# A change to a kernel

A Trainium2 kernel in raw Bass for eight cores. Each change is traced through the code before it is run; then its result is given, and at the end why.

## The inputs

From the reference program:

~~~python
kernel_name = 'mk_seq_postln_d1_jaxref_2048_e02376'
def setup_inputs(seed: int = 0):
    np.random.seed(seed)
    _w = jnp.asarray
    def _L0_attn_setup():
        import jax, jax.numpy as jnp
        import numpy as np
        D_MODEL = 2048
        NUM_HEADS = 16
        HEAD_DIM = D_MODEL // NUM_HEADS
        LAYER_IDX = 0
        NUM_LAYERS = 13
        REINIT_LAMBDA = 0.8
        def _heads(t, B, S):
            return t.reshape(B, S, NUM_HEADS, HEAD_DIM).transpose(0, 2, 1, 3)
        key = jax.random.key(seed)
        ks = jax.random.split(key, 8)
        B, S = (2, 2048)
        x = jax.random.normal(ks[0], (B, S, D_MODEL), dtype=jnp.float32)
        init = 1.0 / np.sqrt(D_MODEL)
        def w(k):
            return jax.random.uniform(k, (D_MODEL, D_MODEL), dtype=jnp.float32, minval=-init, maxval=init)
        lam_init = REINIT_LAMBDA * ((LAYER_IDX + 1) / NUM_LAYERS)
        return {'x': x, 'q1_w': w(ks[1]), 'k1_w': w(ks[2]), 'q2_w': w(ks[3]), 'k2_w': w(ks[4]), 'v_w': w(ks[5]), 'o_w': w(ks[6]), 'lambda_param': jnp.full((NUM_HEADS,), lam_init, dtype=jnp.float32)}
    _L0_attn_in = _L0_attn_setup()
    def _L0_ffn_setup():
        import jax, jax.numpy as jnp
        import numpy as np
        EPS = 1e-07
        def per_token_quant_int8(x, eps=EPS):
            absmax = jnp.max(jnp.abs(x), axis=-1, keepdims=True)
            scale = jnp.maximum(absmax, eps) / 127.0
            q = jnp.clip(jnp.round(x / scale), -128, 127).astype(jnp.int8)
            return (q, scale)
        key = jax.random.key(seed)
        k1, k2, k3, k4 = jax.random.split(key, 4)
        B, S, IN, OUT = (4, 4096, 2048, 2048)
        x = jax.random.normal(k1, (B, S, IN), dtype=jnp.float32)
        weight = jax.random.randint(k2, (OUT, IN), -127, 128, dtype=jnp.int32).astype(jnp.int8)
        w_scale = jax.random.uniform(k3, (OUT, 1), dtype=jnp.float32) * 0.01 + 0.0001
        bias = jax.random.normal(k4, (OUT,), dtype=jnp.float32)
        return {'x': x, 'weight': weight, 'w_scale': w_scale, 'bias': bias}
    _L0_ffn_in = _L0_ffn_setup()
    _d = {
        "L0_attn_x": _L0_attn_in["x"],
        "L0_attn_q1_w": _L0_attn_in["q1_w"],
        "L0_attn_k1_w": _L0_attn_in["k1_w"],
        "L0_attn_q2_w": _L0_attn_in["q2_w"],
        "L0_attn_k2_w": _L0_attn_in["k2_w"],
        "L0_attn_v_w": _L0_attn_in["v_w"],
        "L0_attn_o_w": _L0_attn_in["o_w"],
        "L0_attn_lambda_param": _L0_attn_in["lambda_param"],
        "L0_ffn_weight": _L0_ffn_in["weight"],
        "L0_ffn_w_scale": _L0_ffn_in["w_scale"],
        "L0_ffn_bias": _L0_ffn_in["bias"],
    }
    _x0 = _d["L0_attn_x"]
    _d["L0_attn_x"] = jax.random.normal(jax.random.fold_in(jax.random.key(seed), 1), (8, 2048, 2048), dtype=_x0.dtype)
    del _x0
    return _d
~~~

## The kernel

This version passes the check below. Parts that the changes do not touch are left out, as marked.

~~~python
from contextlib import ExitStack
import numpy as np
import concourse.bass as bass
import concourse.mybir as mybir
from concourse.bass_utils import run_bass_kernel_spmd
F32 = mybir.dt.float32
BF16 = mybir.dt.bfloat16
F16 = mybir.dt.float16
I8 = mybir.dt.int8
AX = mybir.AxisListType.X
OP = mybir.AluOpType
AF = mybir.ActivationFunctionType
D = 2048
S = 2048
H = 16
NC_ = 16
NT = 16
NB = 4
NM = 5
GPH = NB * NM
NSTEP = H * NT
WSLOTS = 7
PVLAG = 8
NPC = 4
PCH = NC_ // NPC
NPRE = 3
HC = H - 1
FILL = (0, 8, 8, 8, 3, 12, 12, 12, 3, 8, 12, 12, 3, 12, 12, 12)
TB_MAJOR = (0, H - 1)
INV_SQRT_HD = 1.0 / np.sqrt(128.0)
MAGIC = 12582912.0
LN_EPS = 1e-5
Q_EPS = 1e-7
INV_D = 1.0 / 2048.0
INV127 = 1.0 / 127.0
def group_of(h, grp):
    if h in TB_MAJOR:
        return grp // NM, grp % NM
    return grp % NB, grp // NB
def group_at(h, tb, m):
    return GPH * h + (tb * NM + m if h in TB_MAJOR else m * NB + tb)
def fill_units():
    units, g = [], 0
    for i in range(NPRE):
        for qr in range(4):
            units.append([(i, qr, g, c) for c in range(HC if i == 0 else H)])
            g += 1
    head = units[0][:12] + units[1][:12] + units[0][12:] + units[1][12:]
    return head + [u for grp in units[2:] for u in grp]
FUNITS = fill_units()
NFG = 4 * NPRE
FREST = sum(FILL)
FMID = (FREST + len(FUNITS)) // 2
def first_moment(i):
    if i <= NPRE:
        return i + 1
    return 6 if i == NPRE + 1 else 2 * i - 1
def first_col(i):
    return 4 if 1 <= i < NPRE else 0
def last_moment(i):
    if i < 2:
        return 5 + 2 * i
    return min(2 * i + 4, i + NT + 1)
def fill_span(qt):
    return sum(FILL[:qt]), sum(FILL[:qt + 1])
def fill_groups(lo, hi):
    return [u[2] for u in FUNITS[lo:hi] if u[3] == (HC if u[0] == 0 else H) - 1]
def build_program():
    nc = bass.Bass("TRN2", target_bir_lowering=False)
    xt_d = nc.dram_tensor("xT", [NB, 128, NC_ * 512], F32, kind="ExternalInput").ap()
    x_d = nc.dram_tensor("x", [NT, 4, 128, 512], F32, kind="ExternalInput").ap()
    w_d = nc.dram_tensor("wqkv", [H * NM, NPC, 128, PCH * 128], F32, kind="ExternalInput").ap()
    wo_d = nc.dram_tensor("wo", [NC_, 4, 128, 512], F32, kind="ExternalInput").ap()
    wf_d = nc.dram_tensor("wffn", [NC_, 4, 128, 512], I8, kind="ExternalInput").ap()
    wob_d = nc.dram_tensor("wob", [NC_, 4, 128, 512], BF16).ap()
    wsb_d = nc.dram_tensor("wsb", [128, D], F32, kind="ExternalInput").ap()
    bb_d = nc.dram_tensor("bb", [128, D], F32, kind="ExternalInput").ap()
    lam_d = nc.dram_tensor("lam", [128, H], F32, kind="ExternalInput").ap()
    out_d = nc.dram_tensor("out", [S, D], F32, kind="ExternalOutput").ap()
    osc_d = nc.dram_tensor("osc", [NT, HC, 128, 128], BF16).ap()
    with ExitStack() as top:
        E = top.enter_context
        def sems(*names):
            return [E(nc.semaphore(n)) for n in names]
# ... lines 85 to 87 left out
        sPJ, sEV, sS, sEXP, sST, sD, sPV, sOE, sVT = sems(
            "sPJ", "sEV", "sS", "sEXP", "sST", "sD", "sPV", "sOE", "sVT")
# ... lines 90 to 95 left out
        sOC = [sOC0, sOC1]
        sPU, sPX, sOF0, sOF1 = sems("sPU", "sPX", "sOF0", "sOF1")
        sOF = [sOF0, sOF1]
        sXI = sems("sXI0", "sXI1", "sXI2", "sXI3")
        sXJ = sems("sXJ0", "sXJ1", "sXJ2", "sXJ3")
        sOS = sems("sOS0", "sOS1", "sOS2", "sOS3")
        sTQ = sems("sTQ0", "sTQ1")
        sA, sF, sZ, sSQ, sQ, sZ2, sVC, sNF, sNL, sRN, sGC, sFE = sems(
            "sA", "sF", "sZ", "sSQ", "sQ", "sZ2", "sVC", "sNF", "sNL", "sRN", "sGC", "sFE")
        scale_all = E(nc.sbuf_tensor("scale_all", [128, NT], F32))
        o15 = E(nc.sbuf_tensor("o15", [128, S], BF16))
        xw = E(nc.sbuf_tensor("xw", [128, NC_ * S], BF16))
        psS = [E(nc.psum_tensor("psS0", [128, 1024], F32)), E(nc.psum_tensor("psS1", [128, 1024], F32))]
        psP = E(nc.psum_tensor("psP", [128, 1024], F32))
        psO = E(nc.psum_tensor("psO", [128, 1024], F32))
        blk = E(nc.Block())
        with ExitStack() as pc:
            C = pc.enter_context
            xr = [C(nc.sbuf_tensor(f"xr{i}", [128, D], F32)) for i in range(2)]
            oc = C(nc.sbuf_tensor("oc", [128, 2 * HC * 128], BF16))
            xr.append(C(nc.sbuf_tensor("xr2", [128, D], F32)))
            wf = C(nc.sbuf_tensor("wf", [128, NC_ * D], BF16))
            xr.append(C(nc.sbuf_tensor("xr3", [128, D], F32)))
            wsb = C(nc.sbuf_tensor("wsb_sb", [128, D], F32))
            bb = C(nc.sbuf_tensor("bb_sb", [128, D], F32))
            qb = C(nc.sbuf_tensor("qb", [128, D], BF16))
            tf = C(nc.sbuf_tensor("tf", [128, 1024], F32))
            qt_ = [C(nc.sbuf_tensor("qT0", [128, NC_, 128], BF16))]
            f16 = C(nc.sbuf_tensor("f16", [128, 1024], F16))
            qt_.append(C(nc.sbuf_tensor("qT1", [128, NC_, 128], BF16)))
            dump = C(nc.sbuf_tensor("dump", [128, 1024], BF16))
            st = C(nc.sbuf_tensor("st", [128, 16], F32))
            stp = C(nc.sbuf_tensor("stp", [128, 4 * NPRE], F32))
            mv = C(nc.sbuf_tensor("mv", [128, 4], F32))
            lv = C(nc.sbuf_tensor("lv", [128, 16], F32))
        with ExitStack() as pa:
            A = pa.enter_context
            wr = A(nc.sbuf_tensor("wr", [128, WSLOTS * 2048], BF16))
            qk = [A(nc.sbuf_tensor("qk0", [128, 4 * S], BF16))]
            vt = A(nc.sbuf_tensor("vt", [128, 2 * S], BF16))
            vv = [A(nc.sbuf_tensor("vv0", [128, NT, 128], BF16))]
            p1 = A(nc.sbuf_tensor("p1", [128, 4 * S], BF16))
            p2 = A(nc.sbuf_tensor("p2", [128, 3 * S], BF16))
            dt = [A(nc.sbuf_tensor("dt0", [128, NT, 512], BF16)), A(nc.sbuf_tensor("dt1", [128, NT, 512], BF16))]
            qk.append(A(nc.sbuf_tensor("qk1", [128, 4 * S], BF16)))
            vv.append(A(nc.sbuf_tensor("vv1", [128, NT, 128], BF16)))
            ot = A(nc.sbuf_tensor("ot", [128, 1024], BF16))
            lam_sb = A(nc.sbuf_tensor("lam_sb", [128, H], F32))
            neglam = A(nc.sbuf_tensor("neglam", [128, H], F32))
            acc = A(nc.sbuf_tensor("acc", [128, 16], F32))
            ss = A(nc.sbuf_tensor("ss", [128, 4], F32))
            rr = A(nc.sbuf_tensor("rr", [128, 4], F32))
            gg = A(nc.sbuf_tensor("gg", [128, 2], F32))
            def add_fill(ve, g):
                i, qr = g // 4, g % 4
                ve.wait_ge(sPU, g + 1)
                if qr == 0:
                    ve.wait_ge(sXI[i], 16)
                z = xr[i][:, qr * 512:(qr + 1) * 512]
                ve.scalar_tensor_tensor(z, psP[:, (g % 2) * 512:(g % 2) * 512 + 512], 1.0, z, OP.mult, OP.add,
                                        accum_out=stp[:, g:g + 1]).then_inc(sPX, 1)
            banks = [psP[:, 0:512], psP[:, 512:1024], psO[:, 0:512], psO[:, 512:1024],
                     psS[0][:, 0:512], psS[0][:, 512:1024], psS[1][:, 0:512], psS[1][:, 512:1024]]
            def vturned(h):
                return 16 * (NB + h)
            def wcount(i):
                return 16 * (i // WSLOTS + (0 if i % WSLOTS < NM else 1))
            def dest(h, tb, m):
                if m == 0:
                    return vt[:, (h % 2) * S + tb * 512:(h % 2) * S + (tb + 1) * 512]
                return qk[h % 2][:, (m - 1) * S + tb * 512:(m - 1) * S + (tb + 1) * 512]
            @blk.gpsimd
            def _(g):
                def wload(i):
                    g.dma_start(
                        out=wr[:, (i % WSLOTS) * 2048:(i % WSLOTS + 1) * 2048].rearrange("p (q t) -> p q t", q=NPC),
                        in_=w_d[i].rearrange("q p t -> p q t")).then_inc(sW[i % WSLOTS], 16)
                def xpiece(tb, p):
                    w = PCH * 512
                    g.dma_start(out=xw[:, tb * 8192 + p * w:tb * 8192 + (p + 1) * w],
                                in_=xt_d[tb][:, p * w:(p + 1) * w]).then_inc(sX[tb][p], 16)
                def wpiece(i, p):
                    w = PCH * 128
                    g.dma_start(out=wr[:, i * 2048 + p * w:i * 2048 + (p + 1) * w],
                                in_=w_d[i, p]).then_inc(sX[0][p], 16)
                for n in range(NB * NPC):
                    tb, p = n // NPC, n % NPC
                    if tb >= 1:
                        ob, op = (n - 3) // NPC, (n - 3) % NPC
                        g.wait_ge(sX[ob][op], 16 * (NM + 1) if ob == 0 else 16)
                    xpiece(tb, p)
                    if tb == 0:
                        for i in range(NM):
                            wpiece(i, p)
                wload(5)
                wload(6)
                for i in range(WSLOTS, H * NM):
                    old = i - WSLOTS
                    freed = group_at(old // NM, NB - 1, old % NM) + 1
                    g.wait_ge(sPJ, max(freed, GPH + 2 * old) if old < 2 * WSLOTS else freed)
                    if wcount(i) > 16:
                        g.wait_ge(sW[i % WSLOTS], wcount(i) - 16)
                    wload(i)
                    if i % 4 == 0 and i >= 16:
                        g.dma_start(out=wob_d[i // 4 - 4], in_=wo_d[i // 4 - 4]).then_inc(sWC, 16)
            @blk.sync
            def _(sy):
                sy.dma_start(out=lam_sb[:], in_=lam_d).then_inc(sLAM, 16)
                def vtrans(h, tb, n):
                    sy.wait_ge(sEV, group_at(h, tb + n - 1, 0) + 1)
                    if tb == 0:
                        if h >= 2:
                            sy.wait_ge(sPV, NB * (h - 1))
                        if h >= 1:
                            sy.wait_ge(sVT, vturned(h - 1))
                    sy.dma_start_transpose(out=vv[h % 2][:, 4 * tb:4 * (tb + n), :],
                                           in_=vt[:, (h % 2) * S + tb * 512:(h % 2) * S + (tb + n) * 512]
                                           ).then_inc(sVT, 16)
                def dtrans(s):
                    b, j = s // 4, s % 4
                    sy.wait_ge(sD, s + 1)
                    if b >= 1:
                        sy.wait_ge(sDT[j], 16 * b)
                    if b >= 2:
                        sy.wait_ge(sPV, b - 1)
                    sy.dma_start_transpose(
                        out=dt[b % 2][:, :, j * 128:(j + 1) * 128],
                        in_=p1[:, j * S:(j + 1) * S]).then_inc(sDT[j], 16)
                def owrite(b):
                    h, qb = b // 4, b % 4
                    sy.wait_ge(sOE, b + 1)
                    if b >= 2:
                        sy.wait_ge(sOW[b % 2], 16 * (b // 2))
                    sy.dma_start(
                        out=osc_d[qb * 4:qb * 4 + 4, h].rearrange("j p t -> p j t"),
                        in_=ot[:, (b % 2) * 512:(b % 2) * 512 + 512].rearrange("p (j t) -> p j t", j=4),
                    ).then_inc(sOW[b % 2], 16)
                def vstep(h):
                    return max((group_at(h, NB - 1, 0) - GPH * h + 1) * NC_ // 20, PVLAG - 3)
                for tb in range(NB):
                    vtrans(0, tb, 1)
                for s in range(NSTEP):
                    dtrans(s)
                    if s // NT + 1 < H and s % NT == vstep(s // NT + 1):
                        vtrans(s // NT + 1, 0, NB)
                    if s % 4 == 3 and s >= PVLAG + 1 and (s - PVLAG - 1) // 4 < NB * HC:
                        owrite((s - PVLAG - 1) // 4)
            @blk.tensor
            def _(te):
                def proj_first(tb, p, m):
                    g = tb * NM + m
                    if m == 0:
                        if tb == 0 and p == 0:
                            te.wait_ge(sX[0][1], 16 * (NM + 1))
                        te.wait_ge(sX[tb][p], 16 * (NM + 1) if tb == 0 else 16)
                    if p == 0 and g >= 8:
                        te.wait_ge(sEV, g - 7)
# ... lines 253 to 256 left out
                    if p == NPC - 1:
                        mm.then_inc(sPJ, 1)
                def proj(h, u):
                    grp, c = u // NC_, u % NC_
# ... lines 261 to 273 left out
                def score(s, j):
# ... lines 275 to 282 left out
                    for n in range(2):
                        k0 = (2 * a + 1) * S + half * 1024 + n * 512
                        mm = te.matmul(psS[k % 2][:, n * 512:(n + 1) * 512], q,
                                       qk[h % 2][:, k0:k0 + 512], start=True, stop=True)
                    mm.then_inc(sS, 1)
                def pv(b, kt):
                    h = b // 4
                    if kt == 0:
                        for j in range(4):
                            te.wait_ge(sDT[j], 16 * (b + 1))
                        te.wait_ge(sVT, vturned(h))
                        if b >= 2:
                            te.wait_ge(sOE, b - 1)
# ... lines 296 to 298 left out
                    if kt == NT - 1:
                        mm.then_inc(sPV, 1)
                for tb in range(NB):
                    for p in range(NPC):
                        for m in range(NM):
                            proj_first(tb, p, m)
                def fill(n):
                    i, qr, g, c = FUNITS[n]
                    if c == 0:
                        if g % 4 == 0:
                            te.wait_ge(sOF[i % 2], 16 * (i // 2 + 1))
                        te.wait_ge(sEV, GPH * H)
                        if g >= 2:
                            te.wait_ge(sPX, g - 1)
                    if g == 0 and c % 4 == 0:
                        te.wait_ge(sWO[c // 4], 64)
                    if c == HC:
                        te.wait_ge(sOE, NB * HC + 1)
                        lhs = o15[:, i * 128:(i + 1) * 128]
                    else:
                        lhs = oc[:, (i % 2) * HC * 128 + c * 128:(i % 2) * HC * 128 + (c + 1) * 128]
                    last = c == (HC if i == 0 else H) - 1
                    mm = te.matmul(psP[:, (g % 2) * 512:(g % 2) * 512 + 512], lhs,
                                   xw[:, c * D + qr * 512:c * D + (qr + 1) * 512], start=(c == 0), stop=last)
# ... lines 323 to 342 left out
                for half in range(2):
                    te.wait_ge(sEXP, 4 * NSTEP - 1 + half)
                    te.wait_ge(sOE, NB * HC + 1)
                    for n in range(2):
                        mm = te.matmul(psS[half][:, n * 512:(n + 1) * 512], o15[:, 0:128],
                                       xw[:, HC * D + half * 1024 + n * 512:HC * D + half * 1024 + (n + 1) * 512],
                                       start=True, stop=True)
                    mm.then_inc(sA, 1)
                for u in range(FMID, len(FUNITS)):
                    fill(u)
# ... lines 353 to 355 left out
            def _(sc):
                def oevac(b):
                    sc.wait_ge(sPV, b + 1)
                    if 2 <= b < NB * HC:
                        sc.wait_ge(sOW[b % 2], 16 * (b // 2))
                    sc.copy(ot[:, (b % 2) * 512:(b % 2) * 512 + 512] if b < NB * HC
                            else o15[:, (b % NB) * 512:(b % NB) * 512 + 512],
                            psO[:, (b % 2) * 512:(b % 2) * 512 + 512]).then_inc(sOE, 1)
                for s in range(NSTEP):
                    for j in range(4):
                        k = 4 * s + j
                        a, half = j // 2, j % 2
                        if j == 0 and s >= 4:
                            sc.wait_ge(sDT[s % 4], 16 * (s // 4))
                        if j == 2 and s >= 3:
                            sc.wait_ge(sD, s - 2)
                        sc.wait_ge(sS, k + 1)
                        base = (s % 4) * S if a == 0 else (s % 3) * S
                        out = (p1 if a == 0 else p2)[:, base + half * 1024:base + half * 1024 + 1024]
                        sc.activation(out, psS[k % 2][:], AF.Exp, scale=INV_SQRT_HD,
                                      accum_out=acc[:, (s % 4) * 4 + j:(s % 4) * 4 + j + 1]).then_inc(sEXP, 1)
                        if j == 1 and s >= PVLAG + 1 and (s - PVLAG - 1) % 4 == 0:
                            oevac((s - PVLAG - 1) // 4)
            @blk.vector
            def _(ve):
                def evac(g):
# ... lines 382 to 384 left out
                    if tb == 0 and m == 0 and h >= 2:
                        ve.wait_ge(sVT, vturned(h - 2))
                    src = banks[g % 8] if h == 0 else psP[:, (g % 2) * 512:(g % 2) * 512 + 512]
                    ve.tensor_copy(dest(h, tb, m), src).then_inc(sEV, 1)
                def combine(s):
                    h, r = s // NT, s % 2
                    a4 = (s % 4) * 4
                    pa_, pb_ = p1[:, (s % 4) * S:(s % 4 + 1) * S], p2[:, (s % 3) * S:(s % 3 + 1) * S]
                    ve.wait_ge(sEXP, 4 * s + 4)
                    ve.tensor_tensor(ss[:, 2 * r:2 * r + 2], acc[:, a4:a4 + 4:2], acc[:, a4 + 1:a4 + 4:2],
                                     OP.add).then_inc(sST, 1)
                    ve.wait_ge(sST, 4 * s + 1)
                    ve.reciprocal(rr[:, 2 * r:2 * r + 2], ss[:, 2 * r:2 * r + 2]).then_inc(sST, 1)
                    ve.wait_ge(sST, 4 * s + 2)
                    ve.tensor_scalar(gg[:, r:r + 1], rr[:, 2 * r + 1:2 * r + 2], neglam[:, h:h + 1], None,
                                     OP.mult).then_inc(sST, 1)
                    ve.tensor_scalar(pa_, pa_, rr[:, 2 * r:2 * r + 1], None, OP.mult).then_inc(sST, 1)
                    ve.wait_ge(sST, 4 * s + 4)
                    ve.scalar_tensor_tensor(pa_, pb_, gg[:, r:r + 1], pa_, OP.mult, OP.add).then_inc(sD, 1)
                ve.wait_ge(sLAM, 16)
                ve.tensor_scalar(neglam[:], lam_sb[:], -1.0, None, OP.mult)
# ... lines 406 to 417 left out
                combine(NSTEP - 1)
                for g in fill_groups(FREST, FMID):
                    add_fill(ve, g)
        psA = psS
        psF = [[psP, psO], psS]
        @blk.gpsimd
        def _(g):
            def woload(c):
                g.wait_ge(sPJ, group_at(H - 1, c // 4, NM - 1) + 1)
                g.dma_start(out=xw[:, c * D:(c + 1) * D].rearrange("p (q t) -> p q t", q=4),
                            in_=wob_d[c].rearrange("q p t -> p q t")).then_inc(sWO[c // 4], 16)
            def ocfirst(i):
                b = NB * (HC - 1) + i // 4
                g.wait_ge(sOW[b % 2], 16 * (b // 2 + 1))
                if i >= 2:
                    g.wait_ge(sPU, 4 * (i - 1))
                    g.wait_ge(sOF[i % 2], 16 * (i // 2))
                g.dma_start(
                    out=oc[:, (i % 2) * HC * 128:(i % 2 + 1) * HC * 128].rearrange("p (h t) -> p h t", h=HC),
                    in_=osc_d[i].rearrange("h p t -> p h t")).then_inc(sOF[i % 2], 16)
            def xload(i):
                g.dma_start(out=xr[i % 4][:].rearrange("p (q t) -> p q t", q=4),
                            in_=x_d[i].rearrange("q p t -> p q t")).then_inc(sXI[i % 4], 16)
            def wfload(c):
                g.dma_start(out=wf[:, c * D:(c + 1) * D].rearrange("p (q t) -> p q t", q=4),
                            in_=wf_d[c].rearrange("q p t -> p q t")).then_inc(sWF[c // 4], 16)
            def at_step(qt):
                g.wait_ge(sS, 4 * (NT * HC + qt))
            g.wait_ge(sWC, 16 * NC_)
            for c in range(8):
                woload(c)
            ocfirst(0)
            for c in range(8, NC_):
                woload(c)
            xload(0)
            at_step(4)
            ocfirst(1)
            xload(1)
            ocfirst(2)
            at_step(8)
            xload(2)
            g.wait_ge(sVT, 16 * (NB + H - 1))
            g.wait_ge(sPV, NB * HC)
            for c in range(6):
                at_step(9 + c)
                wfload(c)
            ocfirst(3)
            g.wait_ge(sPV, NB * H - 1)
            for c in range(14, 16):
                wfload(c)
            g.wait_ge(sD, NSTEP)
            for c in range(11, 14):
                wfload(c)
            gn = [0]
            def tick(inst):
                gn[0] += 1
                inst.then_inc(sGC, 1)
                g.wait_ge(sGC, gn[0])
            def moments(n, scol, col):
                g.wait_ge(sSQ, 2 * n)
                m, e = mv[:, 0:1], mv[:, 1:2]
                var, r0, t = (lv[:, col + j:col + j + 1] for j in range(3))
                r, nb = lv[:, col + 4:col + 5], lv[:, col + 5:col + 6]
                tick(g.tensor_tensor(mv[:, 2:4], st[:, scol:scol + 2], st[:, scol + 2:scol + 4], OP.add))
                tick(g.tensor_scalar(mv[:, 0:2], mv[:, 2:4], INV_D, None, OP.mult))
                tick(g.tensor_tensor(t, m, m, OP.mult))
                tick(g.tensor_tensor(t, e, t, OP.subtract))
                tick(g.tensor_scalar(var, t, LN_EPS, None, OP.add))
                tick(g.tensor_tensor(r0, var, lv[:, 15:16], OP.pow))
                tick(g.tensor_tensor(t, r0, r0, OP.mult))
                tick(g.tensor_tensor(t, t, var, OP.mult))
                tick(g.tensor_scalar(t, t, -0.5, 1.5, OP.mult, OP.add))
                tick(g.tensor_tensor(r, r0, t, OP.mult))
                tick(g.tensor_tensor(t, m, r, OP.mult))
                g.tensor_scalar(nb, t, -1.0, None, OP.mult).then_inc(sRN, 1)
            def first(i):
                if 1 <= i < NPRE:
                    g.wait_ge(sPX, 4 * i + 4)
                    tick(g.tensor_tensor(st[:, 4:8:2], stp[:, 4 * i:4 * i + 2], stp[:, 4 * i + 2:4 * i + 4], OP.add))
                moments(first_moment(i), first_col(i), 0)
            tick(g.memset(lv[:, 15:16], -0.5))
            first(0)
            for j in range(4):
# ... lines 501 to 503 left out
            first(1)
            first(2)
            first(3)
            for i in range(NT):
                moments(last_moment(i), 8 + 4 * (i % 2), 8)
                if i == 0:
                    first(4)
                if 2 <= i < NT - 3:
                    first(i + 3)
        @blk.sync
        def _(sy):
            def ocload(i):
                if i == 4:
                    sy.wait_ge(sPU, NFG)
                else:
                    sy.wait_ge(sA, 2 * (i - 3))
                if i >= 6:
                    sy.wait_ge(sOC[i % 2], 16 * (i // 2 - 2))
                sy.dma_start(
                    out=oc[:, (i % 2) * HC * 128:(i % 2 + 1) * HC * 128].rearrange("p (h t) -> p h t", h=HC),
                    in_=osc_d[i].rearrange("h p t -> p h t")).then_inc(sOC[i % 2], 16)
            def qtrans(i):
                sy.wait_ge(sQ, 2 * (i + 1))
                if i >= 2:
                    sy.wait_ge(sF, 2 * (i - 1))
                    sy.wait_ge(sTQ[i % 2], 16 * (i // 2))
                sy.dma_start_transpose(out=qt_[i % 2][:], in_=qb[:]).then_inc(sTQ[i % 2], 16)
            def xload(i):
                sy.wait_ge(sOS[i % 4], 32 * (i // 4))
                sy.dma_start(out=xr[i % 4][:].rearrange("p (q t) -> p q t", q=4),
                             in_=x_d[i].rearrange("q p t -> p q t")).then_inc(sXJ[i % 4], 16)
            def store(i):
                for half in range(2):
                    sy.wait_ge(sNL, 2 * i + half + 1)
                    sy.dma_start(out=out_d[i * 128:(i + 1) * 128, half * 1024:(half + 1) * 1024],
                                 in_=xr[i % 4][:, half * 1024:(half + 1) * 1024]).then_inc(sOS[i % 4], 16)
            sy.wait_ge(sOW[0], 16 * NB * HC // 2)
            sy.wait_ge(sOW[1], 16 * NB * HC // 2)
            ocload(4)
            sy.wait_ge(sPV, NB * H)
            sy.dma_start(out=xr[3][:].rearrange("p (q t) -> p q t", q=4),
                         in_=x_d[3].rearrange("q p t -> p q t")).then_inc(sXJ[3], 16)
# ... lines 546 to 560 left out
        def _(te):
            def outproj(i):
                if i == NPRE:
                    te.wait_ge(sOF[i % 2], 16 * (i // 2 + 1))
                else:
                    te.wait_ge(sOC[i % 2], 16 * (i // 2 - 1))
                te.wait_ge(sOE, NB * HC + 1 + i // 4)
                for half in range(2):
                    te.wait_ge(sZ, 2 * (i - NPRE) + half + 1)
                    for c in range(NC_):
                        lhs = (o15[:, i * 128:(i + 1) * 128] if c == HC else
                               oc[:, (i % 2) * HC * 128 + c * 128:(i % 2) * HC * 128 + (c + 1) * 128])
                        for n in range(2):
                            mm = te.matmul(
                                psA[half][:, n * 512:(n + 1) * 512], lhs,
                                xw[:, c * D + half * 1024 + n * 512:c * D + half * 1024 + (n + 1) * 512],
                                start=(c == 0), stop=(c == NC_ - 1))
                    mm.then_inc(sA, 1)
            def ffn(i):
                te.wait_ge(sTQ[i % 2], 16 * (i // 2 + 1))
                for half in range(2):
                    if i == 0:
                        te.wait_ge(sPX, NFG)
                        te.wait_ge(sOE, NB * H)
                    elif i == NT - 2:
                        te.wait_ge(sZ, 2 * (NT - NPRE + 1))
                    elif i == NT - 1:
                        te.wait_ge(sFE, 2 * (i - 2) + half + 1)
                    else:
                        te.wait_ge(sFE, 2 * (i - 1) + half + 1)
                    for c in range(NC_):
                        if i == 0 and half == 0 and c % 4 == 0:
                            te.wait_ge(sWF[c // 4], 64)
                        for n in range(2):
                            mm = te.matmul(
                                psF[i == NT - 2][half][:, n * 512:(n + 1) * 512],
                                qt_[i % 2][:, c, :],
                                wf[:, c * D + half * 1024 + n * 512:c * D + half * 1024 + (n + 1) * 512],
                                start=(c == 0), stop=(c == NC_ - 1))
                    mm.then_inc(sF, 1)
            outproj(NPRE)
            for i in range(NT):
                ffn(i)
                if i == 0:
                    outproj(NPRE + 1)
                if i >= 2 and i + NPRE < NT:
                    outproj(i + NPRE)
        @blk.scalar
        def _(sc):
            nsq = [0]
            def squares(i, half, col):
                nsq[0] += 1
                if nsq[0] >= 2:
                    sc.wait_ge(sSQ, nsq[0] - 1)
                sc.activation(dump[:], xr[i % 4][:, half * 1024:(half + 1) * 1024], AF.Square,
                              accum_out=st[:, col + 2 * half + 1:col + 2 * half + 2]).then_inc(sSQ, 1)
            def normalise(i, n, col, sem):
                sc.wait_ge(sRN, n)
                for half in range(2):
                    y = xr[i % 4][:, half * 1024:(half + 1) * 1024]
                    sc.activation(y, y, AF.Identity, scale=lv[:, col + 4:col + 5],
                                  bias=lv[:, col + 5:col + 6]).then_inc(sem, 1)
            def first_norm(i):
                for half in range(2):
                    if 1 <= i < NPRE:
                        sc.wait_ge(sPX, 4 * i + 2 * half + 2)
                    else:
                        sc.wait_ge(sZ, 2 * (i if i == 0 else i - NPRE + 1) + half + 1)
                    squares(i, half, first_col(i))
                normalise(i, first_moment(i), 0, sNF)
            def last_norm(i):
                for half in range(2):
                    sc.wait_ge(sZ2, 2 * i + half + 1)
                    squares(i, half, 8 + 4 * (i % 2))
                normalise(i, last_moment(i), 8, sNL)
            first_norm(0)
            for b in range(NB * H - 2, NB * H):
                sc.wait_ge(sPV, b + 1)
                sc.copy(o15[:, (b % NB) * 512:(b % NB + 1) * 512],
                        psO[:, (b % 2) * 512:(b % 2 + 1) * 512]).then_inc(sOE, 1)
            first_norm(1)
            first_norm(2)
            first_norm(3)
            for i in range(NT):
                last_norm(i)
                if i == 0:
                    first_norm(4)
                if 2 <= i < NT - 3:
                    first_norm(i + 3)
        @blk.vector
        def _(ve):
            vn = [0]
            def tick(inst):
                vn[0] += 1
                inst.then_inc(sVC, 1)
            def fence():
                ve.wait_ge(sVC, vn[0])
            def add_x(i, half):
                k = 2 * (i if i == 0 else i - NPRE + 1) + half
                ve.wait_ge(sA, k + 1)
                if half == 0:
                    if i == 0:
                        ve.wait_ge(sPX, 4)
                    elif i == NPRE:
                        ve.wait_ge(sXJ[i], 16)
                    else:
                        ve.wait_ge(sXJ[i % 4], 16 * (i // 4 + (1 if i % 4 == NPRE else 0)))
                z = xr[i % 4][:, half * 1024:(half + 1) * 1024]
                ve.scalar_tensor_tensor(z, psA[half][:], 1.0, z, OP.mult, OP.add,
                                        accum_out=st[:, 2 * half:2 * half + 1]).then_inc(sZ, 1)
            def quantise(i):
                y = xr[i % 4][:]
                am, inv = lv[:, 6:7], lv[:, 7:8]
                ve.wait_ge(sNF, 2 * i + 2)
                tick(ve.tensor_reduce(am, y, AX, OP.max, apply_absolute_value=True))
                fence()
                tick(ve.tensor_scalar(scale_all[:, i:i + 1], am, Q_EPS, INV127, OP.max, OP.mult))
                fence()
                tick(ve.reciprocal(inv, scale_all[:, i:i + 1]))
                fence()
                if i >= 1:
                    ve.wait_ge(sTQ[(i - 1) % 2], 16 * ((i - 1) // 2 + 1))
                for half in range(2):
                    hs = slice(half * 1024, (half + 1) * 1024)
                    tick(ve.tensor_scalar(tf[:], xr[i % 4][:, hs], inv, MAGIC, OP.mult, OP.add))
                    fence()
                    ve.tensor_scalar(qb[:, hs], tf[:], MAGIC, None, OP.subtract).then_inc(sQ, 1)
                    ve.wait_ge(sQ, 2 * i + half + 1)
            def add_ffn(i, half):
                hs = slice(half * 1024, (half + 1) * 1024)
                z = xr[i % 4][:, hs]
                c = 8 + 4 * (i % 2) + 2 * half
                if i >= 2:
                    ve.wait_ge(sNL, 2 * (i - 1))
                ve.wait_ge(sF, 2 * i + half + 1)
                ve.scalar_tensor_tensor(tf[:], psF[i == NT - 2][half][:], scale_all[:, i:i + 1], wsb[:, hs],
                                        OP.mult, OP.mult).then_inc(sFE, 1)
                ve.wait_ge(sFE, 2 * i + half + 1)
                tick(ve.tensor_tensor(f16[:], tf[:], bb[:, hs], OP.add))
                fence()
                ve.scalar_tensor_tensor(z, f16[:], 1.0, z, OP.mult, OP.add,
                                        accum_out=st[:, c:c + 1]).then_inc(sZ2, 1)
                ve.wait_ge(sZ2, 2 * i + half + 1)
            add_x(0, 0)
            add_x(0, 1)
# ... lines 706 to 713 left out
            for i in range(NT):
                if i == NT - 3:
                    quantise(NT - 1)
                add_ffn(i, 0)
                add_ffn(i, 1)
                if i < 2:
                    quantise(i + 3)
                if 3 <= i < NT - 3:
                    quantise(i + 2)
# ... lines 723 to 725 left out
                if 2 <= i < NT - 3:
                    add_x(i + 3, 0)
                    add_x(i + 3, 1)
    return nc
_NC_CACHE = None
def kernel(L0_attn_x, L0_attn_q1_w, L0_attn_k1_w, L0_attn_q2_w, L0_attn_k2_w,
           L0_attn_v_w, L0_attn_o_w, L0_attn_lambda_param,
           L0_ffn_weight, L0_ffn_w_scale, L0_ffn_bias):
    global _NC_CACHE
    B = L0_attn_x.shape[0]
    def head_major(w):
        wt = np.ascontiguousarray(np.asarray(w).T)
        return wt.reshape(16, 128, 16, 128).transpose(2, 1, 0, 3)
    parts = [head_major(w) for w in (L0_attn_v_w, L0_attn_q1_w, L0_attn_k1_w,
                                     L0_attn_q2_w, L0_attn_k2_w)]
    wqkv = np.stack(parts, axis=1).reshape(16 * 5, 128, 4, 4 * 128)
    wqkv = np.ascontiguousarray(wqkv.transpose(0, 2, 1, 3))
    def quarters(a):
        return np.ascontiguousarray(a.reshape(16, 128, 4, 512).transpose(0, 2, 1, 3))
    wo = quarters(np.asarray(L0_attn_o_w).T)
    wffn = quarters(np.asarray(L0_ffn_weight).T)
    wsb = np.ascontiguousarray(np.broadcast_to(
        np.asarray(L0_ffn_w_scale)[:, 0][None, :], (128, 2048)))
    bb = np.ascontiguousarray(np.broadcast_to(
        np.asarray(L0_ffn_bias)[None, :], (128, 2048)))
    lam = np.ascontiguousarray(np.broadcast_to(
        np.asarray(L0_attn_lambda_param)[None, :], (128, 16)))
    if _NC_CACHE is None:
        _NC_CACHE = build_program()
    nc = _NC_CACHE
    in_maps = []
    for b in range(B):
        xb = np.ascontiguousarray(np.asarray(L0_attn_x[b]))
        xt = xb.T.reshape(16, 128, 4, 512).transpose(2, 1, 0, 3)
        in_maps.append({
            "xT": np.ascontiguousarray(xt).reshape(4, 128, 16 * 512),
            "x": quarters(xb),
            "wqkv": wqkv, "wo": wo, "wffn": wffn,
            "wsb": wsb, "bb": bb, "lam": lam,
        })
    res = run_bass_kernel_spmd(nc, in_maps, core_ids=list(range(8)))
    out = np.stack([np.asarray(r["out"]) for r in res.results], axis=0)
    return out.astype(np.float32)
~~~

## The check

Each version is built for the chip and then run in the instruction-level simulator with its race detector on. The run must end, and the outputs must be finite and agree with the reference within bounds. A version can fail by a data race, a semaphore race, a deadlock, NaN or inf, wrong values, a read of memory that it has not written, or a refusal by the build. The simulator fills memory that was never written with NaN and refuses most reads of bytes that still belong to an earlier tile. The race detector takes semaphore waits and drains, with what follows from them, as order. Queue order serves between TensorE's matmuls and transposes, except in the row-tile case below; on another engine it does not order a compute instruction's write after an earlier compute instruction's read, whatever the distance. It also counts as data races, when nothing orders them, two engines on one PSUM bank and 32-partition quadrant, reads included; two matmuls from different row tiles of one tiling mode into one bank and quadrant; and two Pool instructions in which different Q7 cores both read or both write the same 16 partitions, the cores being counted from each operand's start partition. A wait on an engine's compute instruction covers its earlier compute instructions. Most reads of SBUF or PSUM bytes last written under another tensor's name are refused, padding included.

## Change 1, to the kernel above

~~~diff
--- before.py
+++ after.py
@@ -25,7 +25,7 @@
 PCH = NC_ // NPC
 NPRE = 3
 HC = H - 1
-FILL = (0, 8, 8, 8, 3, 12, 12, 12, 3, 8, 12, 12, 3, 12, 12, 12)
+FILL = (3, 12, 9, 0, 3, 12, 12, 12, 3, 12, 12, 12, 3, 12, 12, 12)
 TB_MAJOR = (0, H - 1)
 INV_SQRT_HD = 1.0 / np.sqrt(128.0)
 MAGIC = 12582912.0
@@ -45,8 +45,9 @@
         for qr in range(4):
             units.append([(i, qr, g, c) for c in range(HC if i == 0 else H)])
             g += 1
-    head = units[0][:12] + units[1][:12] + units[0][12:] + units[1][12:]
-    return head + [u for grp in units[2:] for u in grp]
+    for a, b, n in ((0, 1, 12), (4, 5, HC)):
+        units[a], units[b] = units[a][:n] + units[b][:n], units[a][n:] + units[b][n:]
+    return [u for grp in units for u in grp]
 FUNITS = fill_units()
 NFG = 4 * NPRE
 FREST = sum(FILL)
@@ -77,7 +78,7 @@
     bb_d = nc.dram_tensor("bb", [128, D], F32, kind="ExternalInput").ap()
     lam_d = nc.dram_tensor("lam", [128, H], F32, kind="ExternalInput").ap()
     out_d = nc.dram_tensor("out", [S, D], F32, kind="ExternalOutput").ap()
-    osc_d = nc.dram_tensor("osc", [NT, HC, 128, 128], BF16).ap()
+    osc_d = nc.dram_tensor("osc", [NT, 128, HC * 128], BF16).ap()
     with ExitStack() as top:
         E = top.enter_context
         def sems(*names):
@@ -100,8 +101,8 @@
         sXJ = sems("sXJ0", "sXJ1", "sXJ2", "sXJ3")
         sOS = sems("sOS0", "sOS1", "sOS2", "sOS3")
         sTQ = sems("sTQ0", "sTQ1")
-        sA, sF, sZ, sSQ, sQ, sZ2, sVC, sNF, sNL, sRN, sGC, sFE = sems(
-            "sA", "sF", "sZ", "sSQ", "sQ", "sZ2", "sVC", "sNF", "sNL", "sRN", "sGC", "sFE")
+        sA, sF, sZ, sSQ, sQ, sZ2, sVC, sNF, sNL, sNE, sVAR, sSD, sRN, sGC, sFE = sems(
+            "sA", "sF", "sZ", "sSQ", "sQ", "sZ2", "sVC", "sNF", "sNL", "sNE", "sVAR", "sSD", "sRN", "sGC", "sFE")
         scale_all = E(nc.sbuf_tensor("scale_all", [128, NT], F32))
         o15 = E(nc.sbuf_tensor("o15", [128, S], BF16))
         xw = E(nc.sbuf_tensor("xw", [128, NC_ * S], BF16))
@@ -111,10 +112,17 @@
         blk = E(nc.Block())
         with ExitStack() as pc:
             C = pc.enter_context
-            xr = [C(nc.sbuf_tensor(f"xr{i}", [128, D], F32)) for i in range(2)]
-            oc = C(nc.sbuf_tensor("oc", [128, 2 * HC * 128], BF16))
-            xr.append(C(nc.sbuf_tensor("xr2", [128, D], F32)))
-            wf = C(nc.sbuf_tensor("wf", [128, NC_ * D], BF16))
+            xr1 = C(nc.sbuf_tensor("xr1", [128, D], F32))
+            oc1 = C(nc.sbuf_tensor("oc1", [128, HC * 128], BF16))
+            st = C(nc.sbuf_tensor("st", [128, 24], F32))
+            stp = C(nc.sbuf_tensor("stp", [128, 4 * NPRE], F32))
+            mv = C(nc.sbuf_tensor("mv", [128, 4], F32))
+            lv = C(nc.sbuf_tensor("lv", [128, 16], F32))
+            xr0 = C(nc.sbuf_tensor("xr0", [128, D], F32))
+            xr = [xr0, xr1, C(nc.sbuf_tensor("xr2", [128, D], F32))]
+            wfa = C(nc.sbuf_tensor("wfa", [128, 4 * D], BF16))
+            oc = [C(nc.sbuf_tensor("oc0", [128, HC * 128], BF16)), oc1]
+            wfb = C(nc.sbuf_tensor("wfb", [128, (NC_ - 4) * D], BF16))
             xr.append(C(nc.sbuf_tensor("xr3", [128, D], F32)))
             wsb = C(nc.sbuf_tensor("wsb_sb", [128, D], F32))
             bb = C(nc.sbuf_tensor("bb_sb", [128, D], F32))
@@ -124,10 +132,6 @@
             f16 = C(nc.sbuf_tensor("f16", [128, 1024], F16))
             qt_.append(C(nc.sbuf_tensor("qT1", [128, NC_, 128], BF16)))
             dump = C(nc.sbuf_tensor("dump", [128, 1024], BF16))
-            st = C(nc.sbuf_tensor("st", [128, 16], F32))
-            stp = C(nc.sbuf_tensor("stp", [128, 4 * NPRE], F32))
-            mv = C(nc.sbuf_tensor("mv", [128, 4], F32))
-            lv = C(nc.sbuf_tensor("lv", [128, 16], F32))
         with ExitStack() as pa:
             A = pa.enter_context
             wr = A(nc.sbuf_tensor("wr", [128, WSLOTS * 2048], BF16))
@@ -160,6 +164,8 @@
                 return 16 * (NB + h)
             def wcount(i):
                 return 16 * (i // WSLOTS + (0 if i % WSLOTS < NM else 1))
+            def wf_at(c, lo, hi):
+                return wfa[:, c * D + lo:c * D + hi] if c < 4 else wfb[:, (c - 4) * D + lo:(c - 4) * D + hi]
             def dest(h, tb, m):
                 if m == 0:
                     return vt[:, (h % 2) * S + tb * 512:(h % 2) * S + (tb + 1) * 512]
@@ -227,7 +233,7 @@
                     if b >= 2:
                         sy.wait_ge(sOW[b % 2], 16 * (b // 2))
                     sy.dma_start(
-                        out=osc_d[qb * 4:qb * 4 + 4, h].rearrange("j p t -> p j t"),
+                        out=osc_d[qb * 4:qb * 4 + 4, :, h * 128:(h + 1) * 128].rearrange("j p t -> p j t"),
                         in_=ot[:, (b % 2) * 512:(b % 2) * 512 + 512].rearrange("p (j t) -> p j t", j=4),
                     ).then_inc(sOW[b % 2], 16)
                 def vstep(h):
@@ -316,7 +322,7 @@
                         te.wait_ge(sOE, NB * HC + 1)
                         lhs = o15[:, i * 128:(i + 1) * 128]
                     else:
-                        lhs = oc[:, (i % 2) * HC * 128 + c * 128:(i % 2) * HC * 128 + (c + 1) * 128]
+                        lhs = oc[i % 2][:, c * 128:(c + 1) * 128]
                     last = c == (HC if i == 0 else H) - 1
                     mm = te.matmul(psP[:, (g % 2) * 512:(g % 2) * 512 + 512], lhs,
                                    xw[:, c * D + qr * 512:c * D + (qr + 1) * 512], start=(c == 0), stop=last)
@@ -418,6 +424,28 @@
                 combine(NSTEP - 1)
                 for g in fill_groups(FREST, FMID):
                     add_fill(ve, g)
+        def moments(e, tick, n, scol, col, late=0):
+            e.wait_ge(sSQ, 2 * n)
+            m, x2 = mv[:, 0:1], mv[:, 1:2]
+            var, r0, t = (lv[:, col + j:col + j + 1] for j in range(3))
+            r, nb = lv[:, col + 4:col + 5], lv[:, col + 5:col + 6]
+            tick(e.tensor_tensor(mv[:, 2:4], st[:, scol:scol + 2], st[:, scol + 2:scol + 4], OP.add))
+            tick(e.tensor_scalar(mv[:, 0:2], mv[:, 2:4], INV_D, None, OP.mult))
+            tick(e.tensor_tensor(t, m, m, OP.mult))
+            tick(e.tensor_tensor(t, x2, t, OP.subtract))
+            if late:
+                e.tensor_scalar(var, t, LN_EPS, None, OP.add).then_inc(sVAR, 1)
+                e.wait_ge(sSD, late)
+                tick(e.reciprocal(r0, lv[:, col + 3:col + 4]))
+            else:
+                tick(e.tensor_scalar(var, t, LN_EPS, None, OP.add))
+                tick(e.tensor_tensor(r0, var, lv[:, 15:16], OP.pow))
+            tick(e.tensor_tensor(t, r0, r0, OP.mult))
+            tick(e.tensor_tensor(t, t, var, OP.mult))
+            tick(e.tensor_scalar(t, t, -0.5, 1.5, OP.mult, OP.add))
+            tick(e.tensor_tensor(r, r0, t, OP.mult))
+            tick(e.tensor_tensor(t, m, r, OP.mult))
+            e.tensor_scalar(nb, t, -1.0, None, OP.mult).then_inc(sRN, 1)
         psA = psS
         psF = [[psP, psO], psS]
         @blk.gpsimd
@@ -432,36 +460,49 @@
                 if i >= 2:
                     g.wait_ge(sPU, 4 * (i - 1))
                     g.wait_ge(sOF[i % 2], 16 * (i // 2))
-                g.dma_start(
-                    out=oc[:, (i % 2) * HC * 128:(i % 2 + 1) * HC * 128].rearrange("p (h t) -> p h t", h=HC),
-                    in_=osc_d[i].rearrange("h p t -> p h t")).then_inc(sOF[i % 2], 16)
+                g.dma_start(out=oc[i % 2][:], in_=osc_d[i]).then_inc(sOF[i % 2], 16)
             def xload(i):
                 g.dma_start(out=xr[i % 4][:].rearrange("p (q t) -> p q t", q=4),
                             in_=x_d[i].rearrange("q p t -> p q t")).then_inc(sXI[i % 4], 16)
             def wfload(c):
-                g.dma_start(out=wf[:, c * D:(c + 1) * D].rearrange("p (q t) -> p q t", q=4),
+                g.dma_start(out=wf_at(c, 0, D).rearrange("p (q t) -> p q t", q=4),
                             in_=wf_d[c].rearrange("q p t -> p q t")).then_inc(sWF[c // 4], 16)
-            def at_step(qt):
-                g.wait_ge(sS, 4 * (NT * HC + qt))
+            def at_step(h, qt):
+                g.wait_ge(sS, 4 * (NT * h + qt))
+            g.wait_ge(sPJ, GPH * HC)
+            at_step(HC - 1, 1)
+            xload(0)
             g.wait_ge(sWC, 16 * NC_)
             for c in range(8):
+                at_step(HC - 1, 4 + c)
                 woload(c)
+            g.wait_ge(sVT, vturned(HC - 1))
             ocfirst(0)
-            for c in range(8, NC_):
+            for c in range(8, 12):
+                at_step(HC - 1, 12 + (c - 8) // 2)
                 woload(c)
-            xload(0)
-            at_step(4)
+            for c in range(12, 15):
+                woload(c)
+            at_step(HC, 3)
+            woload(15)
             ocfirst(1)
+            at_step(HC, 5)
             xload(1)
+            at_step(HC, 8)
             ocfirst(2)
-            at_step(8)
+            at_step(HC, 9)
             xload(2)
-            g.wait_ge(sVT, 16 * (NB + H - 1))
-            g.wait_ge(sPV, NB * HC)
-            for c in range(6):
-                at_step(9 + c)
+            for c in range(2):
+                at_step(HC, 11 + 2 * c)
                 wfload(c)
             ocfirst(3)
+            at_step(HC, 14)
+            wfload(2)
+            at_step(HC, 15)
+            g.wait_ge(sVT, vturned(HC))
+            g.wait_ge(sPV, NB * HC)
+            for c in range(3, 6):
+                wfload(c)
             g.wait_ge(sPV, NB * H - 1)
             for c in range(14, 16):
                 wfload(c)
@@ -473,28 +514,11 @@
                 gn[0] += 1
                 inst.then_inc(sGC, 1)
                 g.wait_ge(sGC, gn[0])
-            def moments(n, scol, col):
-                g.wait_ge(sSQ, 2 * n)
-                m, e = mv[:, 0:1], mv[:, 1:2]
-                var, r0, t = (lv[:, col + j:col + j + 1] for j in range(3))
-                r, nb = lv[:, col + 4:col + 5], lv[:, col + 5:col + 6]
-                tick(g.tensor_tensor(mv[:, 2:4], st[:, scol:scol + 2], st[:, scol + 2:scol + 4], OP.add))
-                tick(g.tensor_scalar(mv[:, 0:2], mv[:, 2:4], INV_D, None, OP.mult))
-                tick(g.tensor_tensor(t, m, m, OP.mult))
-                tick(g.tensor_tensor(t, e, t, OP.subtract))
-                tick(g.tensor_scalar(var, t, LN_EPS, None, OP.add))
-                tick(g.tensor_tensor(r0, var, lv[:, 15:16], OP.pow))
-                tick(g.tensor_tensor(t, r0, r0, OP.mult))
-                tick(g.tensor_tensor(t, t, var, OP.mult))
-                tick(g.tensor_scalar(t, t, -0.5, 1.5, OP.mult, OP.add))
-                tick(g.tensor_tensor(r, r0, t, OP.mult))
-                tick(g.tensor_tensor(t, m, r, OP.mult))
-                g.tensor_scalar(nb, t, -1.0, None, OP.mult).then_inc(sRN, 1)
             def first(i):
                 if 1 <= i < NPRE:
                     g.wait_ge(sPX, 4 * i + 4)
                     tick(g.tensor_tensor(st[:, 4:8:2], stp[:, 4 * i:4 * i + 2], stp[:, 4 * i + 2:4 * i + 4], OP.add))
-                moments(first_moment(i), first_col(i), 0)
+                moments(g, tick, first_moment(i), first_col(i), 0)
             tick(g.memset(lv[:, 15:16], -0.5))
             first(0)
             for j in range(4):
@@ -504,11 +528,11 @@
             first(1)
             first(2)
             first(3)
-            for i in range(NT):
-                moments(last_moment(i), 8 + 4 * (i % 2), 8)
+            for i in range(NT - 3):
+                moments(g, tick, last_moment(i), 8 + 4 * (i % 2), 8)
                 if i == 0:
                     first(4)
-                if 2 <= i < NT - 3:
+                if i >= 2:
                     first(i + 3)
         @blk.sync
         def _(sy):
@@ -519,9 +543,7 @@
                     sy.wait_ge(sA, 2 * (i - 3))
                 if i >= 6:
                     sy.wait_ge(sOC[i % 2], 16 * (i // 2 - 2))
-                sy.dma_start(
-                    out=oc[:, (i % 2) * HC * 128:(i % 2 + 1) * HC * 128].rearrange("p (h t) -> p h t", h=HC),
-                    in_=osc_d[i].rearrange("h p t -> p h t")).then_inc(sOC[i % 2], 16)
+                sy.dma_start(out=oc[i % 2][:], in_=osc_d[i]).then_inc(sOC[i % 2], 16)
             def qtrans(i):
                 sy.wait_ge(sQ, 2 * (i + 1))
                 if i >= 2:
@@ -534,7 +556,10 @@
                              in_=x_d[i].rearrange("q p t -> p q t")).then_inc(sXJ[i % 4], 16)
             def store(i):
                 for half in range(2):
-                    sy.wait_ge(sNL, 2 * i + half + 1)
+                    if i == NT - 1 and half == 1:
+                        sy.wait_ge(sNE, 1)
+                    else:
+                        sy.wait_ge(sNL, 2 * i + half + 1)
                     sy.dma_start(out=out_d[i * 128:(i + 1) * 128, half * 1024:(half + 1) * 1024],
                                  in_=xr[i % 4][:, half * 1024:(half + 1) * 1024]).then_inc(sOS[i % 4], 16)
             sy.wait_ge(sOW[0], 16 * NB * HC // 2)
@@ -569,7 +594,7 @@
                     te.wait_ge(sZ, 2 * (i - NPRE) + half + 1)
                     for c in range(NC_):
                         lhs = (o15[:, i * 128:(i + 1) * 128] if c == HC else
-                               oc[:, (i % 2) * HC * 128 + c * 128:(i % 2) * HC * 128 + (c + 1) * 128])
+                               oc[i % 2][:, c * 128:(c + 1) * 128])
                         for n in range(2):
                             mm = te.matmul(
                                 psA[half][:, n * 512:(n + 1) * 512], lhs,
@@ -595,7 +620,7 @@
                             mm = te.matmul(
                                 psF[i == NT - 2][half][:, n * 512:(n + 1) * 512],
                                 qt_[i % 2][:, c, :],
-                                wf[:, c * D + half * 1024 + n * 512:c * D + half * 1024 + (n + 1) * 512],
+                                wf_at(c, half * 1024 + n * 512, half * 1024 + (n + 1) * 512),
                                 start=(c == 0), stop=(c == NC_ - 1))
                     mm.then_inc(sF, 1)
             outproj(NPRE)
@@ -615,8 +640,11 @@
                 sc.activation(dump[:], xr[i % 4][:, half * 1024:(half + 1) * 1024], AF.Square,
                               accum_out=st[:, col + 2 * half + 1:col + 2 * half + 2]).then_inc(sSQ, 1)
             def normalise(i, n, col, sem):
+                if sem is sNL and i >= NT - 3:
+                    sc.wait_ge(sVAR, i + 4 - NT)
+                    sc.activation(lv[:, col + 3:col + 4], lv[:, col:col + 1], AF.Sqrt).then_inc(sSD, 1)
                 sc.wait_ge(sRN, n)
-                for half in range(2):
+                for half in range(1 if n == 2 * NT else 2):
                     y = xr[i % 4][:, half * 1024:(half + 1) * 1024]
                     sc.activation(y, y, AF.Identity, scale=lv[:, col + 4:col + 5],
                                   bias=lv[:, col + 5:col + 6]).then_inc(sem, 1)
@@ -655,6 +683,9 @@
                 inst.then_inc(sVC, 1)
             def fence():
                 ve.wait_ge(sVC, vn[0])
+            def settle(inst):
+                tick(inst)
+                fence()
             def add_x(i, half):
                 k = 2 * (i if i == 0 else i - NPRE + 1) + half
                 ve.wait_ge(sA, k + 1)
@@ -716,6 +747,8 @@
                     quantise(NT - 1)
                 add_ffn(i, 0)
                 add_ffn(i, 1)
+                if i >= NT - 3:
+                    moments(ve, settle, last_moment(i), 8 + 4 * (i % 2), 8, i + 4 - NT)
                 if i < 2:
                     quantise(i + 3)
                 if 3 <= i < NT - 3:
@@ -726,6 +759,9 @@
                 if 2 <= i < NT - 3:
                     add_x(i + 3, 0)
                     add_x(i + 3, 1)
+            ve.wait_ge(sRN, 2 * NT)
+            y = xr[(NT - 1) % 4][:, 1024:2048]
+            ve.tensor_scalar(y, y, lv[:, 12:13], lv[:, 13:14], OP.mult, OP.add).then_inc(sNE, 1)
     return nc
 _NC_CACHE = None
 def kernel(L0_attn_x, L0_attn_q1_w, L0_attn_k1_w, L0_attn_q2_w, L0_attn_k2_w,
~~~

### Trace

1. Hunks in order.
- `FILL` changes: step 0 of the last head gets 3 units; the sum goes from 139 to 141.
- `fill_units` interleaves groups 0/1 (12 each) and groups 4/5 (15 each).
- `osc_d` becomes `[NT, 128, HC*128]`; `owrite`, `ocfirst`, `ocload` follow.
- New semaphores `sNE`, `sVAR`, `sSD`.
- The `pc` allocation is reordered: `xr1, oc1, st, stp, mv, lv, xr0, xr2, wfa, oc0, wfb, xr3, ...`; `st` grows to 24 columns.
- `wf_at` splits `wf`; `fill`, `outproj`, `ffn` index the new tensors.
- `moments` becomes shared, with a `late` path.
- The GpSimd load order changes: `xload(0)` moves earlier; `at_step` takes a head.
- GpSimd moments stop at `NT-3`; VectorE takes tiles 13 to 15, ScalarE adds a `Sqrt`.
- The last half tile is normalised on VectorE and signalled by `sNE`.

2. Layout. Scope `pc` closes before `pa` opens, so both start at one base and alias. Byte offsets, assuming no padding (the Trainium skill does not say how small tensors are padded):
- `pa`: `wr` 0–28672 (slot 4096 each), `qk0` –45056, `vt` –53248 (half 0 to 49152), `vv0` –57344, `p1` –73728, `p2` –86016, `dt0` –102400, `dt1` –118784, `qk1` –135168.
- New `pc`: `xr1` 0–8192, `oc1` –12032, the four small tensors (96+48+16+64 = 224) –12256, `xr0` –20448, `xr2` –28640, `wfa` –45024, `oc0` –48864, `wfb` –98016, `xr3` –106208.
The total grows by 32 bytes only.

3. Does `xload(0)` overwrite live weight slots? `xr0` covers the tail of slot 2, slot 3 and slot 4. Weight index `i = 5h+m` sits in slot `i % 7`: head 14 uses slots 0–4, head 15 uses 75→5, 76→6, 77→0, 78→1, 79→2. Head 14's projection is covered by `g.wait_ge(sPJ, GPH * HC)`. Slot 2 spans 8192–12288 and holds weight 79, needed through head 15's projection. With `xr0` at 12256 the last 32 bytes of slot 2 would be clobbered; only padding of the small tensors to exactly 12288 avoids it (96+64+32+64 = 256 at 32-byte alignment gives 12032+256 = 12288). That depends on the allocator, so it is left open; the verdict does not rest on it. Under that padding all later offsets shift by 32: `oc0` is 45056–48896, inside `vt` half 0.

4. `woload(c)` writes `xw[:, c*D:(c+1)*D]`, which is token block `c // 4`. Its wait `group_at(15, c//4, 4) + 1` is 305, 310, 315, 320. Head 15 is in `TB_MAJOR`, so that count covers all readers of the block. Closed by the unchanged wait.

5. `ocfirst(0)`: `b = 56`, wait `sOW[0] >= 464`, which is `owrite(56)`, issued at `s = 235`. The added `g.wait_ge(sVT, vturned(HC - 1))` is 16·18 = 288; transposes are four for head 0 plus one per later head, so head h completes at 16·(4+h). Head 14's transpose, the last reader of `vt` half 0, is covered. The following `at_step(14, 12)` is step 236 and reachable.

6. Deadlock in step 0 of head 15? `FILL[0] = 3` runs units `(0,0,0,c)`, c = 0..2, needing `sOF[0] >= 16`, `sEV >= 320`, `sWO[0] >= 64`. All depend on head 14 steps only. The placement of the fill loop is left out. `sWO[3]` needs `woload(15)` after `at_step(15, 3)`, `sS >= 972`; units 0..23 (c below 12) fill steps 0–2 (3+12+9 = 24), step 3 has none, c = 12 arrives in step 4. Consistent.

7. Groups 4/5 interleave: group 4 starts with `sPX >= 3`, group 5 with `sPX >= 4`, on `psP` banks 0 and 1. Group 4's last unit precedes group 5's, so `sPU` order holds. Unit counts: groups 0–3 take 60 units; cumulative `FILL` after step 7 is 63, so group 4 begins in step 7 (cumulative 51 to 63), needing `sOF[1]`, issued after step 3. `ocfirst(2)` needs `sPU >= 4`, done at unit 60. Group 4's c = 15 is unit 90, in step 10 (78 to 90 covers indices 78..89, so step 11). `ocfirst(3)` needs `sPU >= 8`, unit 124, step 13 (117 to 129), reachable without later GpSimd work. No cycle in printed lines.

8. `ocfirst(1)` writes `oc1`, 8192–12032, slot 2 (weight 79). `woload(12)` before it waits `sPJ >= 320`. Closed. `xload(1)` over slots 0–1 and `xload(2)` over slots 5–6 follow the same wait.

9. `wfload(0..2)` write `wfa` chunks, over `qk0` (head 14's q and k). `at_step(15, 11)` covers every head 14 score matmul on TensorE. `wfload(3)` ends at the end of `qk0`. `wfload(4)` begins at 48896: the tail of `vt` half 0 and most of half 1, read by head 15's transpose, covered by `sVT >= vturned(15)` = 304. `wfload(5)` reaches 57088, inside `vv0`, whose last reader is `pv` of head 14, covered by `sPV >= 60`.

10. The later loads moved by 3840−32 bytes or so. Old `wf` started at 8192·3+7680 = 32256, chunk c at 32256+4096c. New chunk c ≥ 4 starts at 48896+4096(c−4) = 32512+4096c, a shift of 256 bytes (correcting the estimate just given). Chunks 14, 15: 89856–98048, inside `dt0` (86016–102400), after `sPV >= 63`; block 62 is the last `dt0` user. Chunks 11–13: 77568–89856, `p2` and the start of `dt0`, after `sD >= 256`. Chunk 10 now spans 73472–77568, `p1` tail and `p2`; its load is left out. `xr3` at 98048–106240 straddles `dt0`/`dt1`, after `sPV >= 64`.

11. The small tensors now lie in slot 2's tail. `add_fill` writes `stp` on VectorE after `sPU`, which follows all projection matmuls and `sEV >= 320`. `g.memset(lv[:, 15:16])` follows `sPJ >= 320`. Closed.

12. Late moments on VectorE. `last_moment(13..15)` = min(30,30), min(32,31), min(34,32) = 30, 31, 32. For i = 13 the wait is `sSQ >= 60`. ScalarE reaches `squares` of tile 13 only after `last_norm(12)` (moment 28) and `first_norm(15)`, whose `normalise` waits `sRN >= 29`; so GpSimd's last use of `mv` and `lv` is ordered, and so is ScalarE's earlier read of `lv[:, 12:14]`. `sRN` gets its VectorE increments only after 29 is waited.

13. Same-engine hazards on VectorE. `var` is written with `sVAR`, ScalarE's `Sqrt` waits it, VectorE waits `sSD`; that chain orders `var` and the rewrite of `t`. The final `nb` op reads `t` and increments `sRN` without a fence; the next `moments` rewrites `t` after `sSQ >= 62`, which follows ScalarE's `sRN >= 30`. Closed. `lv[:, 11]` is rewritten by the next `Sqrt` after `sRN` waits. `add_ffn(15)` writes `st[:, 12]`, read by moments 13: ordered by `settle`. ScalarE's `Sqrt` is legal; `late` = 1, 2, 3 matches `i + 4 - NT`.

14. The ending. ScalarE normalises half 0 of tile 15 (`n == 32`), `sNL` reaches 31, matching `store`. VectorE waits `sRN >= 32`, then writes half 1; ScalarE's `squares` read is covered by `sSQ >= 64`. Both pointer scalars are fp32. `quantise(15)` precedes the late moments and needs only `sNF >= 32`.

15. Weighing. No printed wait chain breaks. The riskiest new access is `xload(0)` next to slot 2, closed by `g.wait_ge(sPJ, GPH * HC)` for slots 3–4, with its lower edge resting on allocation alignment; unpadded, it would race with weight 79. The forecast is a pass, with that race the leading alternative.

Verdict before the run: it passes the check (chance of passing: 66 in 100).

### Result

The version passed the check. It also gave the right result on a Trainium2 chip.

## Why change 1 passed

A near version failed with a data race:

~~~text
RaceCondition: Single-core race (core 0)
READ(wr) without proper synchronization with prior op WRITE(xr0) that updates sXI0 to 16, but this READ only waited on sXI0 >= 0. The prior op is SDMA packets on SWDGE queue 0 (qPoolDynamic) engines 0,1,2,3,4,5,6,7,8,9,10,11,12,13,14,15 (#127 on engine 0).
Prior Instruction I-17611 :  PL DMACopy out=[dt.float32@xr0_set:[[2048, 128], [512, 4], [1, 512]]] in=[dt.float32@x_set:[[512, 128], [65536, 4], [1, 512]]] queue=qPoolDynamic mode=Copy oob_is_err=True cce_op=AluOpType.bypass single_packet=False ant_dge_precooked=False  update:S[sXI0]+=16
[cut]
~~~

From that version to this one:

~~~diff
--- before.py
+++ after.py
@@ -115,8 +115,8 @@
             xr1 = C(nc.sbuf_tensor("xr1", [128, D], F32))
             oc1 = C(nc.sbuf_tensor("oc1", [128, HC * 128], BF16))
-            st = C(nc.sbuf_tensor("st", [128, 16], F32))
+            st = C(nc.sbuf_tensor("st", [128, 24], F32))
             stp = C(nc.sbuf_tensor("stp", [128, 4 * NPRE], F32))
             mv = C(nc.sbuf_tensor("mv", [128, 4], F32))
-            lv = C(nc.sbuf_tensor("lv", [128, 32], F32))
+            lv = C(nc.sbuf_tensor("lv", [128, 16], F32))
             xr0 = C(nc.sbuf_tensor("xr0", [128, D], F32))
             xr = [xr0, xr1, C(nc.sbuf_tensor("xr2", [128, D], F32))]
~~~

`pc` closes before `pa` opens, so `xr0` shares bytes with `wr`. `xload(0)` now waits only `g.wait_ge(sPJ, GPH * HC)` (300) and `at_step(HC - 1, 1)`. That covers head 14's projection but not head 15's weights 75–79 in slots 5, 6, 0, 1, 2. The deciding rule comes from the code: `xr0` must lie wholly in slots 3–4, bytes 12288–20480 from the common base.

`oc1` ends at 12032, so `st`, `stp`, `mv` and `lv` must fill exactly 256 bytes. For the allocator's rounding, the two runs imply 32 bytes.
- Passing version, `st` `[128, 24]` and `lv` `[128, 16]`: 96+64+32+64 = 256.
- Near version, `st` `[128, 16]` and `lv` `[128, 32]`: 64+64+32+128 = 288, so `xr0` ends at 20512, 32 bytes into slot 5.

Unrounded, the near version would total 256 and fit, while this one would total 224 and overlap slot 2.

The message reports a `wr` read unordered against the `xr0` load I-17611 on `sXI0`. The reader is cut; it is likely a head 15 projection matmul on weight 75. The same `xload(0)` and waits stand in the passing version, where placement alone protects them. The near version on a chip: not run.

The trace in hindsight. Step 3 decided it, but left the alignment a guess and tested only the lower edge; it missed slot 5 (weight 75), the likely site of the near version's race.

False steps:
- Step 1, "from 139 to 141": the old sum is 137.
- Step 3, "`xr0` covers the tail of slot 2": the runs imply 12288–20480, so step 2's unpadded offsets from `lv`'s end onward are 32 low.
- Step 3, "the verdict does not rest on it": it does.
- Step 7, "step 13 (117 to 129)": the first 13 entries of the new `FILL` sum to 105 and the first 14 to 117, so unit 124 falls in step 14.
- Step 14, "needs only `sNF >= 32`": `quantise(15)` also waits `sTQ[0] >= 128`, the transpose of tile 14.

The pass settles the doubt about weight 79; this version lacks that overlap. Steps 6, 7 and 10 rested partly on left-out lines: the fill loop's placement and chunk 10's load.

To carry over. When a load is moved earlier into a tensor that aliases a ring of slots still partly live, add up its start and end in bytes with the allocator's rounding, and check both edges against the slots that its waits do not cover.
